# A change to a kernel

A Trainium2 kernel in raw Bass. Each change is traced through the code before it is run; then its result is given, and at the end why.

## The inputs

From the reference program:

~~~python
kernel_name = 'mk_early_fusion_d2_tok_img256_r4_55ae3b'
~~~

The reference program's inputs, by name, type and shape:

~~~text
x: float32 [16, 1, 96, 96]
txt: float32 [16, 128, 64]
L0_tok_W: float32 [7, 64]
L0_tok_b: float32 [64]
L0_ffn_attention_mask: float32 [8, 1, 1, 1024]
L0_ffn_wr: float32 [64, 1]
L0_ffn_br: float32 [1]
L0_ffn_w1: float32 [64, 256]
L0_ffn_b1: float32 [256]
L0_ffn_w2: float32 [256, 64]
L0_ffn_b2: float32 [64]
L1_attn_wq: float32 [1024, 64]
L1_attn_wkv: float32 [128, 64]
L1_attn_wo: float32 [64, 1024]
L1_attn_q_norm_w: float32 [64]
L1_attn_k_norm_w: float32 [64]
L1_ffn_router_w: float32 [32, 64]
L1_ffn_router_b: float32 [32]
L1_ffn_W1: float32 [32, 64, 16]
L1_ffn_b1: float32 [32, 16]
L1_ffn_W2: float32 [32, 16, 64]
L1_ffn_b2: float32 [32, 64]
~~~

## The kernel

This version passes the check below. Parts that the changes do not touch are left out, as marked.

~~~python
from contextlib import ExitStack
import concourse.bass as bass
from concourse import mybir
ALU = mybir.AluOpType
ACT = mybir.ActivationFunctionType
AX_X = mybir.AxisListType.X
F32 = mybir.dt.float32
F32R = mybir.dt.float32r
BF16 = mybir.dt.bfloat16
I32 = mybir.dt.int32
U32 = mybir.dt.uint32
P = 128
NB = 16
PAIRS = NB // 2
D = 64
HALF = 64
T = P + HALF
# ... lines 18 to 20 left out
NH = 16
# ... lines 22 to 25 left out
TOPK = T // 2 - 1
LN_EPS = 1e-5
RMS_EPS = 1.1920929e-07
NEG = -1e30
FAR = 2.0 ** 100
RSQRT_SEED = 0x5F3759DF
MASK_COLS = dict(mask01=128, mask2=192, b01=128, b21=64, b22=64, a01=128, a21=128, a22=128)
SHAPE_COLS = dict(ident=128, rope=192, iota=32, before=384, resize=32)
WEIGHT_COLS = dict(wo01=512, wo2=512, w1=256, w2=128, wr=128, br=1, b1=2, b2=64, qn=64, kn=64,
                   rout=32, rb=32, e1=512, e2=256, e2b=64, tok=64)
def offsets(cols):
    at, out = 0, {}
    for name, width in cols.items():
        out[name] = (at, at + width)
        at += width
    return out, at
# ... lines 42 to 79 left out
C_ORDER = ["E0", "E1", "V0", "E2", "V1", "E3", "V2", "E4", "V3", "X0", "E5", "X1", "V4", "E6", "V5", "wo0", "E7", "V6",
           "E8", "V7", "X2", "E9", "X3", "E10", "E11", "wo1", "E12", "V8", "E13", "V9", "V10", "X4", "X5", "wo2"]
D_ORDER = ["ln", "xT", "logits", "pick", "oneT", "h0", "h1", "h2", "h3", "out"]
B_ORDER = ["ln", "xs", "xT", "q00", "q01", "sq00", "q10", "sq01", "q11", "sq10", "q20", "sq11", "q21", "sq20", "kv", "sq21",
           "sqk", "rot0", "rot1", "rot2", "rotk", "rms", "mk", "kk", "kTh", "kTl", "m0", "hi0", "m1", "lo0"] \
    + [f"tq0{i}" for i in range(4)] + ["m2", "hi1", "lo1"] + [f"tq1{i}" for i in range(4)] + ["hi2", "lo2"] \
    + ["S0", "S1", "S2", "S3", "mT0", "S4", "S5", "S6", "S7", "mT1"] + [f"tq2{i}" for i in range(4)] \
    + [f"S{n}" for n in range(8, 16)] + ["mT2"]
A_ORDER = ["ln1", "xn1", "xT1", "s01", "s2", "ctx", "ln2", "xn2", "xT2", "route", "rank1", "h1a", "rank2", "h1b",
           "rank3", "y", "h"]
STREAMS = {"A": [("A", x) for x in A_ORDER],
           "B": [("B", x) for x in B_ORDER if x[0] != "S" and x[:2] != "mT"],
           "S": [("B", x) for x in B_ORDER if x[0] == "S" or x[:2] == "mT"],
           "E": [("C", x) for x in C_ORDER if x[0] == "E"],
# ... lines 94 to 131 stand in the diff
        return ((Pair(0, n), chunks[x]) for n in range(PAIRS) for x in STREAMS[stream] if x in chunks)
    streams = {name: steps(name) for name in STREAMS}
    for word in merge.split():
        for _ in range(int(word[1:] or 1)):
            pair, step = next(streams[word[0]])
            step(pair)
    assert all(next(rest, None) is None for rest in streams.values())
def early_fusion(nc, shapes, masks, weights, wqkv, images, txt, out):
    with ExitStack() as ctx:
        def sb(name, shape, dt=F32):
            return ctx.enter_context(nc.sbuf_tensor(name, shape, dt))
        def sem(name):
            return ctx.enter_context(nc.semaphore(name))
        bank = [ctx.enter_context(nc.psum_tensor(f"bank{n}", [P, 512], F32)) for n in range(8)]
        BANK_D, BANK_Q, BANK_S, BANK_A, BANK_E, BANK_O = 0, (1, 2), 3, 4, (5, 6), 7
        cst = sb("cst", [P, SHAPE_N])
        wts = sb("wts", [P, WEIGHT_N])
        def cs(name):
            if name in MASK_AT:
                return msk[:, MASK_AT[name][0]:MASK_AT[name][1]]
            return cst[:, SHAPE_AT[name][0]:SHAPE_AT[name][1]]
        def wt(name):
# ... lines 154 to 160 stand in the diff
        wq_lo = sb("wq_lo", [P, 1152], F32R)
        sh_l01 = sb("sh_l01", [P, P], F32R)
        sh_l21 = sb("sh_l21", [P, P], F32R)
        sh_l22 = sb("sh_l22", [P, P], F32R)
        sh_r01 = sb("sh_r01", [P, 2, NH, P], F32R)
        sh_r21 = sb("sh_r21", [P, 2, NH, HALF], F32R)
        sh_r22 = sb("sh_r22", [P, NH, HALF], F32R)
# ... lines 168 to 180 left out
        pA2 = h1T[:, 1, 0:T]
# ... lines 182 to 185 left out
        rt = sb("rt", [P, 2, T])
        wcol = sb("wcol", [P, NT])
        eq = sb("eq", [P, NT, T])
# ... lines 189 to 209 left out
        xs = ks[:, 0, :, :, :].rearrange("q t c d -> q t (c d)")
        qs = sb("qs", [P, NH, 2 * D], F32R)
        qT = [sb(f"qT{u}", [P, NT, NH, P], F32R) for u in range(2)]
        qT2 = [q[:, 2, :, :].rearrange("k h t -> k (h t)").rearrange("k (b h t) -> k b h t", b=2, h=NH) for q in qT]
        kh = [sb(f"kh{u}", [P, 2, T], F32R) for u in range(2)]
        kl = [sb(f"kl{u}", [P, 2, P], F32R) for u in range(2)]
        kp = [sb(f"kp{u}", [P, 2, 2, P], F32R) for u in range(2)]
        vx = [sb(f"vx{u}", [P, 2, D + 1]) for u in range(2)]
        vp = [sb(f"vp{u}", [P, 2, D + 1]) for u in range(2)]
        negm = sb("negm", [P, 48])
        mT = sb("mT", [80, P], F32R)
        p01 = sb("p01", [P, 3, 4, P])
        p21 = sb("p21", [P, 2, NH, HALF])
        p22 = sb("p22", [P, NH, HALF])
        rec = sb("rec", [P, 6])
        on = sb("on", [P, NH, D])
        oT = sb("oT", [P, NH // 2, P])
        early = q_sb[:, :, :, :].rearrange("q t h d -> q (t h d)")
        img = early[0:IMG, 0:NB * IMG].rearrange("r (b c) -> r b c", b=NB)
        z_sb = early[0:IMG, NB * IMG:NB * IMG + NB * 32]
# ... lines 230 to 254 left out
        s_pe, s_vec, mt_pe, mt_act = sem("s_pe"), sem("s_vec"), sem("mt_pe"), sem("mt_act")
# ... lines 256 to 265 left out
        def _(sp):
            sp.dma_start(cst[:, :], shapes).then_inc(ld_w, 16)
            sp.dma_start(img, images).then_inc(ld_img, 16)
            sp.dma_start(msk, masks).then_inc(ld_w, 16)
            sp.dma_start(w_raw, wqkv).then_inc(ld_w, 16)
            sp.dma_start(wts[:, :], weights).then_inc(ld_w, 16)
            tv = txt.rearrange("(p k) t d -> k t p d", k=2)
            for k in range(2):
                sp.dma_start(h0[64:128, :, k, :], tv[k, 0:64]).then_inc(ld_txt, 16)
                sp.dma_start(h0[64 * k:64 * k + 64, :, 2, :], tv[k, 64:128]).then_inc(ld_txt, 16)
            sp.wait_ge(tok_act, 2)
            sp.wait_ge(set_vec, SET_VEC)
            for m, (o_r, o_c) in enumerate([(0, 0), (1, 0), (0, 1), (1, 1), (3, 2), (2, 3), (3, 3)]):
                sp.dma_start(feat_ib[m:m + 1, :, :, :].rearrange("m i b j -> m i (b j)"),
                             f_sb[8 * o_r:8 * o_r + 8, o_c, :, :].rearrange("i b j -> i (b j)")).then_inc(feat_dma, 16)
            r01, r21, r22 = (r.bitcast(F32) for r in (sh_r01[:, :, :, :], sh_r21[:, :, :, :], sh_r22[:, :, :]))
            rows_of = mT[:, :].bitcast(F32)
            def m_rows(t):
                def f(pair):
                    done = m_row[t][pair.par]
                    sp.wait_ge(mt_act, pair.n * NT + t + 1)
                    if pair.n > 0:
                        sp.wait_ge(e_pe, (pair.n - 1) * 14 + (4, 8, 14)[t])
                    if t < 2:
                        sp.dma_start(r01[0:1, t, :, :], rows_of[32 * t:32 * t + 16, :]).then_inc(done, 16)
                        return
                    for b in range(2):
                        rows = rows_of[32 * t + 8 * b:32 * t + 8 * b + 8, :]
                        sp.dma_start(r21[127:128, b, :, :].rearrange("o h t -> o (h t)"), rows).then_inc(done, 16)
                        sp.dma_start(r22[64 * b:64 * b + 1, :, :].rearrange("o h t -> o (h t)"), rows).then_inc(done, 16)
                return f
            def store(pair):
                sp.wait_ge(d_vec, after(D_VEC, pair, "out"))
                o = o_sb[pair.par]
                two = out[part(pair.n * 2, 2), :, :]
                sp.dma_start(two[:, 0:P, :].rearrange("b t d -> t b d"), o[:, 0:2, :]).then_inc(stored[pair.par], 16)
                for k in range(2):
                    sp.dma_start(out[part(pair.n * 2 + k, 1), P:T, :].rearrange("b t d -> t b d"),
                                 o[64 * k:64 * k + 64, 2:3, :]).then_inc(stored[pair.par], 16)
            run_program(MERGE["sp"], {**{("B", f"mT{t}"): m_rows(t) for t in range(NT)}, ("D", "out"): store})
            for u in range(2):
                sp.wait_ge(stored[u], 16 * OUT_DMAS * PAIRS // 2)
# ... lines 308 to 310 left out
        def _(ve):
# ... lines 312 to 315 left out
                ve.wait_ge(set_vec, n_set[0])
            then_wait(ve.memset(feat_ib, 1.0))
            ve.wait_ge(set_pool, 1)
            for b in range(2):
                h = slice(64 * b, 64 * b + 64)
                ve.memset(xpad[h, b, D:D + 1], 1.0)
                for u in range(2):
# ... lines 323 to 329 stand in the diff
            ve.tensor_copy(sh_l21[:, :], cs("a21"))
            ve.tensor_copy(sh_l22[:, :], cs("a22"))
            ve.tensor_scalar(wqk[:, :], wt("qn"), float(D) ** -0.5, None, ALU.mult)
            then_wait(ve.tensor_copy(wq_hi[:, :], w_raw))
            ve.tensor_tensor(wqk[:, :], wqk[:, :], wt("kn"), ALU.mult)
            then_wait(ve.tensor_tensor(wq_lo[:, :], w_raw, wq_hi[:, :].bitcast(F32), ALU.subtract))
            for g in range(2):
                ve.wait_ge(tok_pe, 3 + g)
                ve.tensor_copy(h0[0:64, 4 * g:4 * g + 4, 0:2, :],
                               bank[BANK_E[g]][0:64, :].rearrange("t (p k d) -> t p k d", k=2, d=D)).then_inc(tok_vec, 1)
            ve.wait_ge(ld_txt, 64)
            ve.wait_ge(tok_vec, 2)
            def sums(src, buf, done):
                for t in range(NT):
                    ins = ve.bn_stats(buf[:, t, :], src[:, t, :])
# ... lines 345 to 349 left out
            def normalise(dst, src, mv, rs, done):
                for t in range(NT):
                    ins = ve.tensor_scalar(dst[:, t, 0:D], src[:, t, :], mv[:, t, 0:1], rs[:, t:t + 1],
# ... lines 353 to 355 left out
            bA = bank[BANK_A]
# ... lines 357 to 370 left out
            def a_ctx(p):
# ... lines 372 to 375 left out
                for t in range(NT):
                    ins = ve.scalar_tensor_tensor(hA[:, t, :], o[:, t, 0:D], recA[:, t:t + 1], hA[:, t, :],
                                                  ALU.mult, ALU.add)
# ... lines 379 to 388 left out
            before = cs("before").rearrange("q (k s) -> q k s", k=2)
            def a_rank1(p):
                ve.wait_ge(a_act, after(A_ACT, p, "route"))
                for t in range(2):
                    ve.tensor_tensor_reduce(junk[t], rt[:, t, 0:P], ident, 1.0, 0.0, ALU.mult, ALU.add,
                                            wcol[:, t:t + 1])
                ve.tensor_tensor_reduce(junk[2].rearrange("q (k s) -> q k s", k=2), rt[:, :, P:T],
                                        ident.rearrange("q (k s) -> q k s", k=2), 1.0, 0.0, ALU.mult, ALU.add,
# ... lines 397 to 411 left out
            def a_y(p):
                ve.wait_ge(a_pe, after(A_PE, p, "y"))
                ve.tensor_tensor(yA, bA[:, 0:NT * D].rearrange("q (t d) -> q t d", t=NT),
                                 wt("b2").unsqueeze(1).broadcast_to([P, NT, D]), ALU.add).then_inc(a_vec, 1)
# ... lines 416 to 418 left out
            def a_h(p):
# ... lines 420 to 423 left out
                ve.tensor_tensor(hB[p.par][:, :, :], hx[:, :, :], yA, ALU.add).then_inc(a_vec, 1)
# ... lines 425 to 436 left out
            rope = cs("rope").rearrange("q (t k c) -> q t k c", t=NT, k=2)
            angles = [rope[:, :, k, :].unsqueeze(3).broadcast_to([P, NT, D // 2, 2]) for k in range(2)]
            def b_q(t, k):
                def f(p):
# ... lines 441 to 443 left out
                    q = bank[BANK_Q[RING_Q.index(f"q{t}{k}") % 2]][:, :].rearrange("q (h i c) -> q h i c", h=8, c=2)
                    for dst, m in ((ta, 0), (tb, 1)):
                        ins = ve.tensor_tensor(dst[:, t, 8 * k:8 * k + 8, :].rearrange("q h (i c) -> q h i c", c=2), q,
                                               rope[:, t, m, :].unsqueeze(1).unsqueeze(3).broadcast_to([P, 8, D // 2, 2]),
# ... lines 448 to 450 left out
            def b_kv(p):
                ve.wait_ge(ring_pe, after(RING_Q, p, "kv"))
                b = bank[BANK_Q[RING_Q.index("kv") % 2]][:, 0:NT * 2 * D].rearrange("q (t n) -> q t n", t=NT)
                k = b[:, :, 0:D].rearrange("q t (i c) -> q t i c", c=2)
                for dst, m in ((ta, 0), (tb, 1)):
                    ins = ve.tensor_tensor(dst[:, :, NH, :].rearrange("q t (i c) -> q t i c", c=2), k, angles[m], ALU.mult)
                ins.then_inc(b_vec, 1)
            def b_sq(t, k):
                def f(p):
                    ve.wait_ge(ring_act, after(RING_Q, p, f"q{t}{k}") + 2)
                    ve.tensor_reduce(ssq[:, t, 8 * k:8 * k + 8], sq[:, k, :].rearrange("q (h d) -> q h d", h=8), AX_X,
                                     ALU.add).then_inc(b_vec, 1)
                return f
            def b_sqk(p):
                ve.wait_ge(ring_act, after(RING_Q, p, "kv") + 2)
                ve.tensor_reduce(ssq[:, :, NH], sq[:, 0, 0:NT * D].rearrange("q (t d) -> q t d", t=NT), AX_X,
                                 ALU.add).then_inc(b_vec, 1)
            def b_rms(p):
                ve.wait_ge(b_vec, after(B_VEC, p, "ssqk"))
                ve.tensor_scalar(nx[:, :], ssq[:, :, :].rearrange("q t h -> q (t h)"), 1.0 / D, RMS_EPS,
                                 ALU.mult, ALU.add).then_inc(b_vec, 1)
# ... lines 472 to 475 left out
                ve.tensor_scalar(ny[:, :].bitcast(I32), nu[:, :].bitcast(I32), -1.0, float(RSQRT_SEED),
                                 ALU.mult, ALU.add).then_inc(b_vec, 1)
                ve.wait_ge(b_vec, after(B_VEC, p, "seed"))
                for n in range(3):
# ... lines 480 to 483 left out
                    ve.scalar_tensor_tensor(ny[:, :], nu[:, :], 1.5, ny[:, :], ALU.add, ALU.mult).then_inc(b_vec, 1)
                    if n < 2:
                        ve.wait_ge(b_vec, after(B_VEC, p, f"n{n}"))
            def b_kk(p):
                ve.wait_ge(b_pool, after(B_POOL, p, "km"))
                k2 = kk[:, :, :].unsqueeze(2).broadcast_to([P, NT, 2, D])
                ve.tensor_copy(ks[:, 0, :, :, :], k2).then_inc(b_vec, 1)
                ve.wait_ge(b_vec, after(B_VEC, p, "khi"))
                ve.tensor_tensor(ks[:, 1, :, :, :], k2, ks[:, 0, :, :, :].bitcast(F32), ALU.subtract).then_inc(b_vec, 1)
# ... lines 493 to 505 stand in the diff
                lo, hi = PAIRS_OF_HEADS.get(v, (0, 2))
                w = 2 * (hi - lo)
                def f(p):
                    o = bank[BANK_O][:, 0:w * (D + 1)].rearrange("q (h d) -> q h d", h=w)
                    ve.wait_ge(o_pe, p.n * NV + v + 1)
                    ve.reciprocal(rec[:, 0:w], o[:, :, D]).then_inc(o_rec, 1)
                    ve.wait_ge(o_rec, p.n * NV + v + 1)
                    scale = rec[:, 0:w].unsqueeze(2).broadcast_to([P, w, D])
                    if v < 8:
                        ve.tensor_tensor(on[:, 4 * (v % 4):4 * (v % 4) + 4, :], o[:, :, 0:D], scale, ALU.mult).then_inc(o_vec, 1)
                    else:
                        ve.tensor_tensor(on2[:, lo:hi, :, :], o[:, :, 0:D].rearrange("q (h b) d -> q h b d", b=2),
                                         scale.rearrange("q (h b) d -> q h b d", b=2), ALU.mult).then_inc(o_vec, 1)
                return f
            def tile3(n, w):
                return bank[BANK_D][:, 0:n * w].rearrange("q (t d) -> q t d", t=n)
            def d_wo(p):
                ve.wait_ge(d_pe, after(D_PE, p, "y2"))
                ve.tensor_tensor(hC[:, :, :], tile3(NT, D), hB[p.par][:, :, :], ALU.add).then_inc(d_vec, 1)
# ... lines 525 to 533 left out
            def d_logits(p):
                ve.wait_ge(d_pe, after(D_PE, p, "logits"))
                ve.tensor_tensor(lg, tile3(NT, EXPERTS), wt("rb").unsqueeze(1).broadcast_to([P, NT, EXPERTS]),
                                 ALU.add).then_inc(d_vec, 1)
            def d_pick(p):
# ... lines 539 to 549 left out
                ve.tensor_tensor(one_hot, cs("iota").unsqueeze(1).broadcast_to([P, NT, EXPERTS]),
                                 ixf[:, :].unsqueeze(2).broadcast_to([P, NT, EXPERTS]), ALU.is_equal).then_inc(d_vec, 1)
                ve.wait_ge(d_vec, after(D_VEC, p, "onehot"))
                ve.tensor_scalar(off, one_hot, -1.0, None, ALU.add).then_inc(d_vec, 1)
            def d_out(p):
                ve.wait_ge(d_pe, after(D_PE, p, "out"))
                ve.scalar_tensor_tensor(o_sb[p.par][:, :, :], tile3(NT, D), 0.0, hC[:, :, :], ALU.max,
                                        ALU.add).then_inc(d_vec, 1)
            run_program(MERGE["ve"], {
                ("A", "ln1"): a_ln1, ("A", "xn1"): a_xn1, ("A", "ctx"): a_ctx, ("A", "ln2"): a_ln2, ("A", "xn2"): a_xn2,
                ("A", "rank1"): a_rank1, ("A", "rank2"): a_rank2, ("A", "rank3"): a_rank3, ("A", "y"): a_y, ("A", "h"): a_h,
# ... lines 561 to 563 left out
                **{("B", f"S{n}"): b_s(n) for n in range(16)},
                **{("C", f"V{v}"): c_v(v) for v in range(NV)},
# ... lines 566 to 568 left out
        def _(gp):
            gp.memset(xa[:, :, :], 1.0)
            gp.memset(xpad[:, :, :], 0.0)
            for u in range(2):
                gp.memset(vx[u][:, :, :], 1.0)
                gp.memset(vp[u][:, :, :], 0.0)
                gp.memset(kp[u][:, :, :, :].bitcast(F32), 0.0)
            gp.memset(ln_eps[:, :], LN_EPS)
            gp.memset(minus_half[:, :], -0.5).then_inc(set_pool, 1)
            gp.wait_ge(ld_w, 64)
# ... lines 579 to 582 left out
            def rstd(mv, rs, sem_pool, names, p, var):
                gp.tensor_tensor(rs[:, :], mv[:, :, 1], ln_eps[:, :], ALU.add).then_inc(sem_pool, 1)
                gp.wait_ge(sem_pool, after(names, p, var))
                gp.tensor_tensor(rs[:, :], rs[:, :], minus_half[:, :], ALU.pow).then_inc(sem_pool, 1)
            def a_ln1(p):
                gp.wait_ge(a_vec, after(A_VEC, p, "stats1"))
                rstd(mvA, rsA, a_pool, A_POOL, p, "var1")
            def a_ln2(p):
                gp.wait_ge(a_vec, after(A_VEC, p, "stats2"))
                rstd(mvA, rsA, a_pool, A_POOL, p, "var2")
            def a_hx(p):
                gp.wait_ge(a_vec, after(A_VEC, p, "xn2"))
                gp.tensor_tensor(hx[:, :, :], hA[:, :, :], xf[:, :, :], ALU.add).then_inc(a_pool, 1)
            def b_ln(p):
                gp.wait_ge(b_vec, after(B_VEC, p, "stats"))
# ... lines 598 to 601 left out
            def b_rot(t):
                def f(p):
                    gp.wait_ge(b_vec, after(B_VEC, p, f"r{t}1"))
                    rotate(*(x[:, t, 0:NH, :].rearrange("q h (i c) -> q (h i) c", c=2) for x in (ta, tb))).then_inc(b_pool, 1)
                return f
            def b_rotk(p):
                gp.wait_ge(b_vec, after(B_VEC, p, "rk"))
                a, b = (x[:, :, NH, :].rearrange("q t (i c) -> q t i c", c=2) for x in (ta, tb))
                gp.tensor_tensor(a[:, :, :, 0], a[:, :, :, 0], b[:, :, :, 1], ALU.subtract)
                gp.tensor_tensor(a[:, :, :, 1], a[:, :, :, 1], b[:, :, :, 0], ALU.add).then_inc(b_pool, 1)
                gp.wait_ge(b_pool, after(B_POOL, p, "rotk"))
# ... lines 613 to 615 left out
            def b_mk(p):
                gp.wait_ge(b_vec, after(B_VEC, p, "n2"))
                gp.wait_ge(b_pool, after(B_POOL, p, "kw"))
                gp.tensor_tensor(kk[:, :, :], kk[:, :, :], rms[:, :, NH].unsqueeze(2).broadcast_to([P, NT, D]),
                                 ALU.mult).then_inc(b_pool, 1)
            def b_m(t):
                def f(p):
                    gp.tensor_tensor(ta[:, t, 0:NH, :], ta[:, t, 0:NH, :],
                                     rms[:, t, 0:NH].unsqueeze(2).broadcast_to([P, NH, D]), ALU.mult).then_inc(b_pool, 1)
                return f
            def b_lo(t):
                def f(p):
                    gp.wait_ge(b_act, after(B_ACT, p, f"hi{t}"))
# ... lines 629 to 631 left out
            def d_ln(p):
                gp.wait_ge(d_vec, after(D_VEC, p, "stats"))
                rstd(mvD, rsD, d_pool, D_POOL, p, "var")
            gp.wait_ge(set_vec, SET_VEC)
# ... lines 636 to 640 left out
        def _(ac):
            def copy(dst, src):
                return ac.activation(dst, src, ACT.Copy)
            ac.wait_ge(ld_w, 64)
            copy(sh_r01[:, :, :, :].rearrange("j b h t -> j (b h) t"),
                 cs("b01").unsqueeze(1).broadcast_to([P, 2 * NH, P])).then_inc(set_act, 1)
            ac.wait_ge(tok_pe, 1)
            copy(z_sb, bank[BANK_E[0]][0:IMG, :]).then_inc(tok_act, 1)
            ac.wait_ge(tok_pe, 2)
            copy(f_sb, bank[BANK_E[1]][0:32, :].rearrange("m (b o j) -> m o b j", b=NB, j=8)).then_inc(tok_act, 1)
            ac.wait_ge(feat_dma, 16 * 7)
            copy(feat, feat_ib.rearrange("m i b j -> m b i j")).then_inc(tok_act, 1)
            ac.nop().then_inc(ring_act, 2)
            ac.nop().then_inc(e_act, 2)
            ac.wait_ge(set_pool, 2)
            bA, bD, bO = bank[BANK_A], bank[BANK_D], bank[BANK_O]
            def a_do(name, dst, src, func=ACT.Copy, **kw):
                def f(p):
                    ac.wait_ge(a_pe, after(A_PE, p, name[0]))
                    ac.activation(dst, src, func, **kw).then_inc(a_act, 1)
# ... lines 661 to 664 left out
            def unit(p, name):
                ac.wait_ge(ring_pe, after(RING_Q, p, name))
                return bank[BANK_Q[RING_Q.index(name) % 2]]
            def b_xt(p):
                copy(xsT[:, :], unit(p, "xT")[:, 0:PT].bitcast(F32R).bitcast(F32)).then_inc(ring_act, 1)
            def b_q(t, k):
                def f(p):
                    ac.wait_ge(b_vec, after(B_VEC, p, f"r{t}{k}"))
                    if t > 0:
                        ac.wait_ge(b_vec, after(B_VEC, p, f"ssq{t - 1}{k}"))
                    ac.activation(sq[:, k, :], unit(p, f"q{t}{k}")[:, :], ACT.Square).then_inc(ring_act, 1)
                return f
            def b_kv(p):
                b = unit(p, "kv")[:, 0:NT * 2 * D].rearrange("q (t n) -> q t n", t=NT)
                ac.wait_ge(b_vec, after(B_VEC, p, "rk"))
                copy(vx[p.par][:, :, 0:D], b[:, 0:2, D:2 * D])
                copy(vp[p.par][0:64, 0, 0:D], b[0:64, 2, D:2 * D])
                copy(vp[p.par][64:128, 1, 0:D], b[64:128, 2, D:2 * D])
                ac.wait_ge(b_vec, after(B_VEC, p, "ssq20"))
                ac.activation(sq[:, 0, 0:NT * D].rearrange("q (t d) -> q t d", t=NT), b[:, :, 0:D],
                              ACT.Square).then_inc(ring_act, 1)
            def b_hi(t):
                def f(p):
                    ac.wait_ge(b_pool, after(B_POOL, p, f"m{t}"))
                    copy(qs[:, :, 0:D], ta[:, t, 0:NH, :]).then_inc(b_act, 1)
                return f
            def b_kth(p):
# ... lines 692 to 694 left out
                copy(kh[u][:, :, 0:P], b[:, 0:2 * P].rearrange("k (b s) -> k b s", b=2))
                copy(kh[u][:, :, P:T], halves2)
                copy(kp[u][:, 0, 0, 0:64], b[:, 2 * P:2 * P + 64])
                copy(kp[u][:, 0, 1, 64:128], b[:, 2 * P + 64:3 * P]).then_inc(ring_act, 1)
            def b_ktl(p):
                b = unit(p, "kTl")
                u = p.par
                copy(kl[u][:, :, :].rearrange("k b s -> k (b s)"), b[:, 0:2 * P])
                copy(kp[u][:, 1, 0, 0:64], b[:, 2 * P:2 * P + 64])
                copy(kp[u][:, 1, 1, 64:128], b[:, 2 * P + 64:3 * P]).then_inc(ring_act, 1)
            def b_tq(t, i):
                def f(p):
                    b = unit(p, f"tq{t}{i}")[:, :]
                    if t < 2:
                        copy(qT[p.par][:, t, 4 * i:4 * i + 4, :].rearrange("k h t -> k (h t)"), b).then_inc(ring_act, 1)
                    else:
                        copy(qT2[p.par][:, :, 4 * i:4 * i + 4, :], b.rearrange("k (h b t) -> k b h t", h=4, b=2)) \
                            .then_inc(ring_act, 1)
                return f
            def b_mt(t):
                def f(p):
# ... lines 716 to 722 stand in the diff
                    dst = p01[:, n % 3, :, :]
                else:
                    buf, s, g = E_TILE2[n - 8]
                    dst = p21[:, s, 8 * g:8 * g + 8, :] if buf == "p21" else p22[:, 8 * g:8 * g + 8, :]
                def f(p):
                    if 3 <= n < 8:
                        ac.wait_ge(o_pe, p.n * NV + n - 2)
                    if n == 8:
                        ac.wait_ge(d_pe, p.n * len(D_PE))
                    ac.wait_ge(e_pe, p.n * 14 + n + 1)
                    ac.activation(dst.rearrange("s h t -> s (h t)"), bank[BANK_E[n % 2]][:, :], ACT.Exp).then_inc(e_act, 1)
                return f
            def c_x(n):
                dst = oT[:, 4 * (n % 2):4 * (n % 2) + 4, :]
                def f(p):
                    if n in (2, 4):
                        ac.wait_ge(d_pe, after(D_PE, p, f"y{n // 2 - 1}"))
                    ac.wait_ge(x_pe, p.n * 6 + n + 1)
                    copy(dst.rearrange("k h t -> k (h t)"), bO[:, :]).then_inc(x_act, 1)
                return f
            def d_do(name, dst, src, func=ACT.Copy):
                def f(p):
                    ac.wait_ge(d_pe, after(D_PE, p, name))
                    ac.activation(dst, src, func).then_inc(d_act, 1)
                return f
            run_program(MERGE["ac"], {
                ("A", "xT1"): a_do(["xT1"], xaT[:, :], bA[0:D, 0:PT]),
                ("A", "s01"): a_do(["s01"], pA01[:, :, :].rearrange("s b t -> s (b t)"), bA[:, 0:2 * T], ACT.Exp, scale=D ** -0.5),
                ("A", "s2"): a_do(["s2"], pA2[:, :], bA[:, 0:T], ACT.Exp, scale=D ** -0.5),
                ("A", "xT2"): a_do(["xT2"], xfT[:, :], bA[0:D, 0:PT]),
                ("A", "route"): a_do(["route"], rt[:, :, :].rearrange("q b t -> q (b t)"), bA[:, 0:2 * T], ACT.Identity,
                                     bias=wt("br")),
                ("A", "h1a"): a_h1(0), ("A", "h1b"): a_h1(1),
                ("B", "xT"): b_xt, **{("B", f"q{t}{k}"): b_q(t, k) for t in range(NT) for k in range(2)},
                ("B", "kv"): b_kv, **{("B", f"hi{t}"): b_hi(t) for t in range(NT)}, ("B", "kTh"): b_kth, ("B", "kTl"): b_ktl,
                **{("B", f"tq{t}{i}"): b_tq(t, i) for t in range(NT) for i in range(4)}, **{("B", f"mT{t}"): b_mt(t) for t in range(NT)},
                **{("C", f"E{n}"): c_e(n) for n in range(14)}, **{("C", f"X{n}"): c_x(n) for n in range(6)},
# ... lines 760 to 763 left out
        def _(pe):
            def mm(dst, lhsT, rhs, start, stop):
                return pe.matmul(dst, lhsT, rhs, start=start, stop=stop, skip_group_check=True)
            resize = cs("resize")[0:IMG, :]
            pe.wait_ge(ld_w, 64)
            pe.wait_ge(ld_img, 16)
            for b in range(NB):
                ins = mm(bank[BANK_E[0]][0:IMG, 32 * b:32 * b + 32], img[:, b, :], resize, True, True)
            ins.then_inc(tok_pe, 1)
            pe.wait_ge(tok_act, 1)
            for b in range(NB):
                ins = mm(bank[BANK_E[1]][0:32, 32 * b:32 * b + 32], z_sb[:, 32 * b:32 * b + 32], resize, True, True)
            ins.then_inc(tok_pe, 1)
            pe.wait_ge(tok_act, 3)
            for g in range(2):
                for b in range(8):
                    ins = mm(bank[BANK_E[g]][0:64, D * b:D * b + D],
# ... lines 781 to 785 left out
            bA, bD, bO, bS = bank[BANK_A], bank[BANK_D], bank[BANK_O], bank[BANK_S]
            def transposes(dst, srcs, eye, done):
                at = 0
                for s in srcs:
# ... lines 790 to 792 left out
                    ins = pe.transpose(dst[0:cols, at:at + rows], s, eye)
                    at += rows
                ins.then_inc(done, 1)
            def a_xt(src, wait, name):
# ... lines 797 to 817 left out
            def a_ctx(p):
                pe.wait_ge(a_act, after(A_ACT, p, "p2"))
                w = D + 1
                for b in range(2):
                    mm(bA[:, w * b:w * b + w], pA01[:, b, 0:P], xa[:, b, :], True, False)
                    mm(bA[:, w * b:w * b + w], pA2[:, 0:P], xpad[:, b, :], False, True)
                for b in range(2):
                    q = slice(64 * b, 64 * b + 64)
                    mm(bA[q, 2 * w:3 * w], pA01[:, b, P:T], xa[:, b, :], True, False)
                    ins = mm(bA[q, 2 * w:3 * w], pA2[:, P:T], xpad[:, b, :], False, True)
                ins.then_inc(a_pe, 1)
            def a_route(p):
                pe.wait_ge(a_act, after(A_ACT, p, "xT2"))
                for b in range(2):
                    c0, c1 = cols(b)
                    mm(bA[:, T * b:T * b + P], wt("wr")[0:D, :], xfT[:, c0], True, True)
                    ins = mm(bA[:, T * b + P:T * b + T], wt("wr")[0:D, :], xfT[:, c1], True, True)
                ins.then_inc(a_pe, 1)
            def a_h1(c):
                def f(p):
                    pe.wait_ge(a_act, after(A_ACT, p, ["route", "h1a"][c]))
                    mm(bA[:, 0:PT], wt("w1")[0:D, P * c:P * c + P], xfT[:, :], True, True).then_inc(a_pe, 1)
                return f
            def a_y(p):
                pe.wait_ge(a_act, after(A_ACT, p, "h1b"))
                w2 = wt("w2").rearrange("k (c d) -> k c d", c=2)
                for t in range(NT):
                    for c in range(2):
                        ins = mm(bA[:, D * t:D * t + D], h1T[:, c, P * t:P * t + P], w2[:, c, :], c == 0, c == 1)
                ins.then_inc(a_pe, 1)
            def unit(p, name):
                pe.wait_ge(ring_act, after(RING_Q, p, name))
                return bank[BANK_Q[RING_Q.index(name) % 2]]
# ... lines 851 to 853 left out
            def b_q(t, k):
                def f(p):
# ... lines 856 to 858 left out
                    mm(b[:, :], xsT[:, P * t:P * t + P], wq_hi[:, 512 * k:512 * k + 512], True, False)
                    mm(b[:, :], xsT[:, P * t:P * t + P], wq_lo[:, 512 * k:512 * k + 512], False, True).then_inc(ring_pe, 1)
                return f
            def b_kv(p):
                b = unit(p, "kv")
                for t in range(NT):
                    mm(b[:, P * t:P * t + P], xsT[:, P * t:P * t + P], wq_hi[:, 1024:1152], True, False)
                    ins = mm(b[:, P * t:P * t + P], xsT[:, P * t:P * t + P], wq_lo[:, 1024:1152], False, True)
# ... lines 867 to 881 left out
                return f
            def b_s(n):
                def f(p):
                    u = p.par
                    if n in (0, 4, 8):
                        pe.wait_ge(mt_act, p.n * NT + n // 4)
                    pe.wait_ge(s_vec, p.n * 16 + n)
# ... lines 889 to 905 stand in the diff
                def f(p):
                    pe.wait_ge(s_vec, p.n * 16 + (4, 8, 16)[t])
                    transposes(bS, [negm[:, 16 * t:16 * t + 16]], ident, mt_pe)
                return f
            def c_e(n):
                def f(p):
                    u = p.par
# ... lines 913 to 915 left out
                    b = bank[BANK_E[n % 2]][:, :]
                    if n < 8:
                        s, h = n // 4, slice(4 * (n % 4), 4 * (n % 4) + 4)
                        parts = [(sh_l01[:, :], sh_r01[:, s, h, :]), (kh[u][:, s, 0:P], qT[u][:, s, h, :]),
                                 (kl[u][:, s, :], qT[u][:, s, h, :])]
                    else:
# ... lines 922 to 924 left out
                        if buf == "p21":
                            parts = [(sh_l21[:, :], sh_r21[:, s, h, :]), (kh[u][:, s, 0:P], q[s]), (kl[u][:, s, :], q[s])]
# ... lines 927 to 929 left out
                    for i, (lhs, rhs) in enumerate(parts):
                        ins = mm(b, lhs, rhs, i == 0, i == len(parts) - 1)
                    ins.then_inc(e_pe, 1)
                return f
            def c_v(v):
                def f(p):
# ... lines 936 to 941 left out
                    if v < 8:
                        pe.wait_ge(e_act, p.n * 14 + v + 3)
                        for j in range(4):
                            ins = mm(bO[:, w * j:w * j + w], p01[:, v % 3, j, :], vx[u][:, v // 4, :], True, True)
                    else:
# ... lines 947 to 949 left out
                        for j in range(hi - lo):
                            h = slice(2 * (lo + j), 2 * (lo + j) + 2)
                            mm(bO[:, 2 * w * j:2 * w * j + 2 * w], p22[:, h, :].rearrange("s h t -> s (h t)"),
                               vp[u][:, :, :].rearrange("s b d -> s (b d)"), True, False)
                            for b in range(2):
                                at = w * (2 * j + b)
                                ins = mm(bO[:, at:at + w], p21[:, b, h, :].rearrange("s h t -> s (h t)"), vx[u][:, b, :],
# ... lines 957 to 959 left out
            def c_x(n):
                def f(p):
# ... lines 962 to 966 left out
                    transposes(bO, [s.rearrange("q h d -> q (h d)") for s in srcs], ident, x_pe)
# ... lines 968 to 998 left out
            def d_h(c):
                def f(p):
                    pe.wait_ge(d_act, after(D_ACT, p, ["oneT", "h0", "h1", "h2"][c]))
                    mm(bD[:, 0:PT], wt("e1")[:, P * c:P * c + P], xdT[:, :], True, True).then_inc(d_pe, 1)
                return f
            def d_out(p):
                pe.wait_ge(d_act, after(D_ACT, p, "h3"))
                e2 = wt("e2").rearrange("k (c d) -> k c d", c=4)
                for t in range(NT):
                    dst = bD[:, D * t:D * t + D]
# ... lines 1009 to 1023 left out
def haar_resize():
# ... lines 1025 to 1030 left out
    def resize(n):
        scale = n / 8
        at = (np.arange(8) + 0.5) * scale - 0.5
# ... lines 1034 to 1041 left out
    row, s, t64 = np.arange(P), np.arange(P), np.arange(HALF)
# ... lines 1043 to 1110 left out
~~~

## The check

Each version is built for the chip and then run in the instruction-level simulator with its race detector on. The run must end, and the outputs must be finite and agree with the reference within bounds. A version can fail by a data race, a semaphore race, a deadlock, NaN or inf, wrong values, a read of memory that it has not written, or a refusal by the build. The simulator fills memory that was never written with NaN and refuses most reads of bytes that still belong to an earlier tile.

## Change 1, to the kernel above

~~~diff
--- before.py
+++ after.py
@@ -94,38 +94,37 @@
            "V": [("C", x) for x in C_ORDER if x[0] != "E"],
            "D": [("D", x) for x in D_ORDER]}
 MERGE = {
-    "pe": "A10 B A B2 A B A B4 A3 B2 A2 B2 S B2 S A S B2 S B2 S A S E S B2 V B2 S B A S B2 S A S B E S B V E S B V S "
-          "E2 S V S B E S V E V S B V S E V3 A E A E2 V E2 B V B E V A V2 B2 A S B V S B V S A S V B2 S V B S B V S "
-          "E2 B S B V B S B D E S D V S A E V S A S V D A S B V S B V S D B S B D A S B D S B E D E V B E D V B A E2 "
-          "V2 A V E2 B V B E2 V A E V2 B2 A S B V S B V S A S V B2 S V B S B V S E2 B S B V B S B D E S D V S A E V "
-          "S A S V D A S B V S B V S D B S B D A S B D S B E D E V B E D V B A E2 V2 A V E2 B V B E2 V A E V2 B2 A S "
-          "B V S B V S A S V B2 S V B S B V S E2 B S B V B S B D E S D V S A E V S A S V D A S B V S B V S D B S B D "
-          "A S B D S B E D E V B E D V B A E2 V2 A V E2 B V B E2 V A E V2 B2 A S B V S B V S A S V B2 S V B S B V S "
-          "E2 B S B V B S B D E S D V S A E V S A S V D A S B V S B V S D B S B D A S B D S B E D E V B E D V B A E2 "
-          "V2 A V E2 B V B E2 V A E V2 B2 A S B V S B V S A S V B2 S V B S B V S E2 B S B V B S B D E S D V S A E V "
-          "S A S V D A S B V S B V S D B S B D A S B D S B E D E V B E D V B A E2 V2 A V E2 B V B E2 V A E V2 B2 A S "
-          "B V S B V S A S V B2 S V B S B V S E2 B S B V S B2 D V S D S B E S B V D S B D S B D E S B D V S B E S V "
-          "D E S V B E S V B D V E3 V2 B E V B E V E V E V2 B2 V S B2 V S V S V B S B2 V S B S2 E2 V B S B2 D S B D "
-          "S V S E D S E S V S D V S D V S D S V E S D S V E2 V D E V2 E2 V E V E2 V E V7 D8",
-    "ac": "A8 B A B A B6 A3 B3 A B5 A B4 S B A E B5 A S B2 E B E B E3 V B E V S E B2 A E A E4 B V B2 V E A B2 A B3 V "
-          "B S B2 V B2 E B2 E B2 D E S A E A D A B V2 B D B D B D S E B D E B E B A B E2 A E2 B V B E B V E A E B2 A "
-          "B3 V B S B2 V B2 E B2 E B2 D E S A E A D A B V2 B D B D B D S E B D E B E B A B E2 A E2 B V B E B V E A E "
-          "B2 A B3 V B S B2 V B2 E B2 E B2 D E S A E A D A B V2 B D B D B D S E B D E B E B A B E2 A E2 B V B E B V "
-          "E A E B2 A B3 V B S B2 V B2 E B2 E B2 D E S A E A D A B V2 B D B D B D S E B D E B E B A B E2 A E2 B V B "
-          "E B V E A E B2 A B3 V B S B2 V B2 E B2 E B2 D E S A E A D A B V2 B D B D B D S E B D E B E B A B E2 A E2 "
-          "B V B E B V E A E B2 A B3 V B S B2 V B2 E B2 E B2 D S B E D B D2 B E D B E V B D E V B E S B2 E3 B E B2 V "
-          "E2 V E B5 V2 B3 S B2 E2 B3 D B S E D E D2 V D V E D S E6 V E2 V E V2 D6",
-    "ve": "A11 B A B7 A B3 A B4 A B3 A6 B S A S4 B S V S2 B2 S B2 S V B S B S V A S B V S B S B A S B V B3 V A B2 V "
-          "A B V A2 V S V S V S A S2 V D S A2 S D S V A D B V S D S V B S V S2 B S B S B2 S B2 A B2 V B A B2 A V B2 "
-          "D B2 V B V A3 V S V S V S A S2 V D S A2 S D S V A D B V S D S V B S V S2 B S B S B2 S B2 A B2 V B A B2 A "
-          "V B2 D B2 V B V A3 V S V S V S A S2 V D S A2 S D S V A D B V S D S V B S V S2 B S B S B2 S B2 A B2 V B A "
-          "B2 A V B2 D B2 V B V A3 V S V S V S A S2 V D S A2 S D S V A D B V S D S V B S V S2 B S B S B2 S B2 A B2 V "
-          "B A B2 A V B2 D B2 V B V A3 V S V S V S A S2 V D S A2 S D S V A D B V S D S V B S V S2 B S B S B2 S B2 A "
-          "B2 V B A B2 A V B2 D B2 V B V A3 V S V S V S A S2 V D S A B S D V S B V D S D S B S V B S B2 S B V S B S "
-          "B2 S B2 V B5 V D B V4 S V S3 V D S D S V S2 D2 S V S2 V S V S4 V2 D V6 D5",
-    "gp": "A4 B3 A B2 A B5 A B5 A B2 A B7 D A B3 A B A B8 D A B3 A B A B8 D A B3 A B A B8 D A B3 A B A B8 D A B3 A B "
-          "A B8 D B11 D B D",
-    "sp": "S6 D S3 D S3 D S3 D S3 D S3 D S3 D2",
+    "pe": "A10 B A B2 A B2 A B3 A2 B2 A2 B2 A S B2 S2 B2 S B2 S A S A S B2 E S B2 S V S B S E S B S V B S B E2 S V S "
+          "B A E S V S B E2 S V B E V A V B E V3 E3 V E2 V A V B2 A V2 B2 A S B2 V S A V S A S B2 V B S B V S2 V S "
+          "B2 E B2 S E D V S E D S V E S E S V E B S E V B D S B V D E S V B D S V B D S V S B D A D B V B V A V A E "
+          "A V E V E B2 E V E2 V B2 A V S B2 V S A V S A B2 V S A S B2 S V S A E S B2 E S B V B S D E S V D E S V E "
+          "B E S V B D B S V D E S V B D S V B D S B V S D E S A D B V B V A V A E A V E V E B2 E V E2 V B2 A V S B2 "
+          "V S A V S A B2 V S A S B2 S V S A E S B2 E S B V B S D E S V D E S V E B E S V B D B S V D E S V B D S V "
+          "B D S B V S D E S A D B V B V A V A E A V E V E B2 E V E2 V B2 A V S B2 V S A V S A B2 V S A S B2 S V S A "
+          "E S B2 E S B V B S D E S V D E S V E B E S V B D B S V D E S V B D S V B D S B V S D E S A D B V B V A V "
+          "A E A V E V E B2 E V E2 V B2 A V S B2 V S A V S A B2 V S A S B2 S V S A E S B2 E S B V B S D E S V D E S "
+          "V E B E S V B D B S V D E S V B D S V B D S B V S D E S A D B V B V A V A E A V E V E B2 E V E2 V B2 A V "
+          "S B2 V S A V S A B2 V S A S B2 S V S A E S B2 E S B V B S D E S V S D E B S E S V B2 D S E V D S V B D V "
+          "S B V D S B V S D E D B V B V E2 V E3 V E2 V B2 V2 B2 V S B2 V S V S V B S B2 S B S V S B2 E B2 S V D E S "
+          "D V S E S E D S V S D V S D V S D S V D S E S D S V E2 V3 E2 V E2 V E2 V E V7 D8",
+    "ac": "A8 B A B2 A B5 A2 B3 A2 B9 S B A2 B2 E B2 S B E B E B E B A E B E2 S V B V B E B E6 V A V B3 A B2 A B3 A "
+          "B2 V S B3 V B2 E B2 D E S E4 B E D V B D B V D E B D S D A B4 A2 E V E V E B3 E3 B2 A B3 A V A B2 V S A "
+          "B3 E B2 E B2 S D E3 B E D V D B E V B D B D2 E S A B4 A2 E V E V E B3 E3 B2 A B3 A V A B2 V S A B3 E B2 E "
+          "B2 S D E3 B E D V D B E V B D B D2 E S A B4 A2 E V E V E B3 E3 B2 A B3 A V A B2 V S A B3 E B2 E B2 S D E3 "
+          "B E D V D B E V B D B D2 E S A B4 A2 E V E V E B3 E3 B2 A B3 A V A B2 V S A B3 E B2 E B2 S D E3 B E D V D "
+          "B E V B D B D2 E S A B4 A2 E V E V E B3 E3 B2 A B3 A V A B2 V S A B3 E B2 E B2 S D E2 B E D E B D V B D V "
+          "B D S D B E B3 E5 V E2 V B8 V2 B3 S B4 E B2 D E S E2 D3 V D V D E S E6 V E2 V E V2 D6",
+    "ve": "A11 B A B14 A B A B A B A5 S B A S2 A S2 B S3 V S2 B S V B S B S B S V B S B S V B5 A V B2 A V B2 V A V B "
+          "A2 V S A V S V S A S3 V D S A D S B V A S V S D B S V D S V B S B S B2 S V B S A B V B3 D B4 V B2 V B A3 "
+          "V2 S V S A S A S A S V D S A S D A S B V A S V D B S V D S V B S B S B2 S V B S A S B V B3 D B4 V B2 V B "
+          "A3 V2 S V S A S A S A S V D S A S D A S B V A S V D B S V D S V B S B S B2 S V B S A S B V B3 D B4 V B2 V "
+          "B A3 V2 S V S A S A S A S V D S A S D A S B V A S V D B S V D S V B S B S B2 S V B S A S B V B3 D B4 V B2 "
+          "V B A3 V2 S V S A S A S A S V D S A S D A S B V A S V D B S V D S V B S B S B2 S V B S A S B V B3 D B4 V "
+          "B2 V B A3 V2 S V S A S A S A S V D S A S D A S B V S B S V S D2 S V B S V B S B2 S V B S B V B3 D B4 V B2 "
+          "V B V2 S V S4 V D S D S V S D2 S V S V S V S5 D V8 D5",
+    "gp": "A4 B5 A B3 A B3 A B6 A B3 A B4 D B A B7 A B2 A B2 D B A B7 A B2 A B2 D B A B7 A B2 A B2 D B A B7 A B2 A "
+          "B2 D B A B7 A B2 A B2 D B12 D2",
+    "sp": "S6 D S3 D S3 D S3 D S3 D S3 D S2 D S D",
 }
 def run_program(merge, chunks):
     def steps(stream):
@@ -154,7 +153,6 @@
             return wts[:, WEIGHT_AT[name][0]:WEIGHT_AT[name][1]]
         ident = cs("ident")
         ident_r = sb("ident_r", [P, P], F32R)
-        ident_b = sb("ident_b", [P, P], BF16)
         mask01 = sb("mask01", [P, P], BF16)
         mask2 = sb("mask2", [P, T], BF16)
         wq_hi = sb("wq_hi", [P, 1152], F32R)
@@ -323,7 +321,6 @@
                     ve.memset(vp[u][h, b, D:D + 1], 1.0)
             ve.wait_ge(ld_w, 64)
             ve.tensor_copy(ident_r[:, :], ident)
-            ve.tensor_copy(ident_b[:, :], ident)
             ve.tensor_copy(mask01[:, :], cs("mask01"))
             ve.tensor_copy(mask2[:, :], cs("mask2"))
             ve.tensor_copy(sh_l01[:, :], cs("a01"))
@@ -493,13 +490,12 @@
             def b_s(n):
                 def f(p):
                     ve.wait_ge(s_pe, p.n * 16 + n + 1)
-                    if n < 8:
-                        src = bank[BANK_S][:, :].rearrange("q (h s) -> q h s", h=4)
-                        dst = negm[:, 4 * n:4 * n + 4]
-                    else:
-                        src = bank[BANK_S][:, 0:2 * T].rearrange("q (h s) -> q h s", h=2)
-                        dst = negm[:, 32 + 2 * (n - 8):34 + 2 * (n - 8)]
-                    ve.tensor_reduce(dst, src, AX_X, ALU.max, negate=True).then_inc(s_vec, 1)
+                    heads, keys, at = (4, P, 4 * n) if n < 8 else (2, T, 32 + 2 * (n - 8))
+                    for j in range(heads):
+                        s = bank[BANK_S][:, keys * j:keys * j + keys]
+                        ins = ve.tensor_tensor_reduce(s, s, mask01[:, :] if n < 8 else mask2[:, :], 1.0, 2.0 * NEG, ALU.add, ALU.max,
+                                                      negm[:, at + j:at + j + 1])
+                    ins.then_inc(s_vec, 1)
                 return f
             on2 = on[:, :, :].rearrange("q (b h) d -> q h b d", b=2)
             def c_v(v):
@@ -716,7 +712,7 @@
                     ac.wait_ge(mt_pe, p.n * NT + t + 1)
                     if p.n > 0:
                         ac.wait_ge(m_row[t][(p.n - 1) % 2], ((p.n - 1) // 2 + 1) * (16 * M_DMAS[t]))
-                    copy(mT[32 * t:32 * t + 16, :], bank[BANK_S][0:16, 0:P]).then_inc(mt_act, 1)
+                    ac.activation(mT[32 * t:32 * t + 16, :], bank[BANK_S][0:16, 0:P], ACT.Copy, scale=-1.0).then_inc(mt_act, 1)
                 return f
             def c_e(n):
                 if n < 8:
@@ -889,17 +885,15 @@
                     if n < 8:
                         t, i = n // 4, n % 4
                         pe.wait_ge(ring_act, after(RING_Q, p, f"tq{t}{i}") + 2)
-                        mm(bS[:, :], ident_b[:, :], mask01[:, :].unsqueeze(1).broadcast_to([P, 4, P]), True, False)
                         for j in range(4):
-                            ins = mm(bS[:, P * j:P * j + P], qT[u][:, t, 4 * i + j, :], kh[u][:, t, 0:P], False, j == 3)
+                            ins = mm(bS[:, P * j:P * j + P], qT[u][:, t, 4 * i + j, :], kh[u][:, t, 0:P], True, True)
                     else:
                         b, i = (n - 8) // 4, n % 4
                         pe.wait_ge(ring_act, after(RING_Q, p, f"tq2{i}") + 2)
-                        mm(bS[:, 0:2 * T], ident_b[:, :], mask2[:, :].unsqueeze(1).broadcast_to([P, 2, T]), True, False)
                         for j in range(2):
                             h = 4 * i + 2 * j
                             ins = mm(bS[:, T * j:T * j + T], qT2[u][:, b, h:h + 2, :].rearrange("k h t -> k (h t)"), kh[u][:, b, :],
-                                     False, j == 1)
+                                     True, True)
                     ins.then_inc(s_pe, 1)
                 return f
             def b_mt(t):
~~~

### Trace

1. The diff, hunk by hunk.
 - `MERGE`: new interleavings for pe, ac, ve, gp and sp. Chunk bodies and the order inside each stream stay.
 - `ident_b` is removed, both the [128,128] BF16 tensor and its VectorE copy.
 - ve `b_s`: one `tensor_reduce(..., negate=True)` becomes 4 or 2 in-place `tensor_tensor_reduce` on `BANK_S`, reading `mask01`/`mask2` and writing `negm` columns. `s_vec` gets one increment.
 - ac `b_mt`: Copy with `scale=-1.0` from `BANK_S` into `mT`.
 - pe `b_s`: the mask matmul goes, and each score matmul is now `True, True`.

2. Merge totals. `run_program` asserts that every stream ends.
 - sp: S is 6+15+2+1 = 24 = 3·8, and D is 8.
 - gp: A is 9+15 = 24. B is 24+60+12 = 96 = 12·8, as in the old string (24+60+12). D is 5+1+2 = 8.
 - The long strings are checked at head and tail below, not totalled.

3. Could the new sp tail `S2 D S D` hang? The store of pair 6 now comes before the `mT2` DMAs of pair 7. Those DMAs feed E8(7) on PE.
 - PE's tail is `... D S E S D S V E2 V3 E2 V E2 V E2 V E V7 D8`. Counted backwards, E13 is alone, then E11-12, E9-10, E7-8, E5-6.
 - The last `D8` is pair 7, so pair 6's `out` precedes E8(7).
 - On ve, `S5 D V8 D5` holds five D per pair, as each period does. The lone D is pair 6's `out`, and it follows the last S.
 - That D waits for PE's D `out`. After it, PE has 14 V-stream items (1+3+1+1+1+7), which begin at V4. The ve `V8` is V4..V10 plus the last V-stream item, so both sides cut at one place. No cycle forms here.

4. Could the gp tail `D B12 D2` hang? D(6) waits behind all of B(7), including `lo2`. PE's D(6) must not precede a B(7) unit that `lo2` needs.
 - Backwards from `D8`, PE's eight earlier D items begin at the `D` in `E B2 S V D E S`. No B follows it, so B(7) is complete on PE first.
 - On ac, the D items before the final `D6` are `D E S E2 D3 V D V D`, six of them, also after the last B. The order is acyclic.

5. Do buffers guarded only by PE order survive? ac `b_kv` overwrites `vx[p.par]` after `ring_pe`, with no wait on V of pair p-2. Safety needs V(0) before kv(2) on PE.
 - PE units of B: xT, six q, kv, kTh, kTl, twelve tq = 22 per pair, so kv(2) is B item 52.
 - In the new head, V item 1 falls after B22, item 13 after B30, item 16 after B36, item 20 after B40. Item 20 is `wo2`(0).
 - V(0) is therefore issued 12 B items early. The Trainium skill's TensorE page says that matmuls start and complete in program order, so kv's `ring_pe` covers those reads. `kh` and `qT` of pair 2 are rewritten later still, and the period repeats. The order holds at the head.

6. PE `b_s`, n=0. Four matmuls write columns 0:128, 128:256, 256:384 and 384:512 with `start=True`. Does the clear of the whole bank's bits spoil an earlier column block? The PSUM page says bits are cleared, not data, and no later matmul accumulates on these columns. For n=8, j=0 and 1 write 0:192 and 192:384 of `bS`, within the 2 KiB bank. Nothing is lost.

7. ve `b_s`, operands. `s` is FP32 PSUM, both input and output. The mask is BF16 in SBUF. The engine thus has one PSUM tensor input and writes a 4-byte dtype. Each element is read and rewritten at its own address.
 - Shapes: [128,128] with `mask01` [P,P], or [128,192] with `mask2` [P,T]. All start at partition 0.
 - The argument order matches `a_rank1`: out, in0, in1, scale, scalar, op0, op1, accumulator.

8. Is the value right? Before, identity times mask put mask[q,s] under every head, and the reduce gave -max. Now `s + mask` is formed in FP32 and folded by max from `2.0 * NEG` = -2e30. If masked entries are near `NEG`, the seed lies below them; the mask contents are left out. Any live score exceeds -2e30, so the seed cannot win a row that has one. The value is finite in FP32.
 - Columns: n=7, j=3 gives 28+3 = 31. n=8, j=0 gives 32, and n=15, j=1 gives 47, inside the 48 of `negm`. They match the old slices.

9. Sign. `negm` now holds +max. Its printed reader is PE `b_mt`, transposing `negm[:, 16 * t:16 * t + 16]` into `bS`. ac then applies `scale=-1.0`, which ScalarE computes as scale·in before the function, so `mT` holds -max again. The DMAs read rows of `mT` as before. The sign flips exactly once.

10. Bank 3 ownership. PE S0 writes, then `s_pe`. ve runs its four in-place operations, and the last increments `s_vec`. PE S1 waits `p.n * 16 + 1`. Do the three operations without an increment escape that wait? VectorE is a strict FIFO and the last one carries the increment, so PE's write follows all four.
 - `mT0`: PE waits `s_vec` ≥ 16n+4, transposes, and ac reads after `mt_pe`. S4 waits `mt_act` ≥ 3n+1, S8 ≥ 3n+2, and S0 of the next pair ≥ 3(n+1). ve's new writes come after `s_pe`, so they never meet ac's read in the bank.
 - `negm` reuse: S0(p+1) on ve follows PE's S0(p+1), which follows `mt_act` and so the transposes of pair p. The write-after-read is ordered.

11. Same-engine neighbours on ve. Consecutive operations touch disjoint PSUM columns and disjoint `negm` columns, so none reads what its predecessor wrote. The masks are copied in setup. A `then_wait` on `wq_hi` and one on `wq_lo` lie between those copies and S0. Both new reads close.

12. Removal of `ident_b`. Its copy carried no increment, so `SET_VEC` is unaffected, and both printed matmuls that used it are gone. PE no longer reads the masks. SBUF shrinks by 256 bytes per partition. Uses in omitted lines cannot be seen.

13. Weighing. The arithmetic, sign, columns and bank handoffs all close. The riskiest new access is VectorE's write into `BANK_S`, closed by `pe.wait_ge(s_vec, p.n * 16 + n)`. What remains is a miscount or a lost implicit order in the middle of the long merges, where the checked head and tail show slack. The forecast is a pass.

Verdict before the run: it passes the check (chance of passing: 83 in 100).

### Result

The version passed the check. It also gave the right result on a Trainium2 chip.

## Why change 1 passed

A near version failed with a data race:

~~~text
RaceCondition: Single-core race (core 0)
WRITE(junkS) without proper synchronization with prior op WRITE(junkS) which is DVE instruction #166, but this WRITE is only synchronized with DVE instructions through #162.
Prior Instruction I-438 : DVE TENSOR_TENSOR_REDUCE_ADD_MAX wait:S[s_pe]>=1 out=[dt.bfloat16@junkS_set:[[192, 128], [1, 128]], dt.float32@negm_set:[[48, 128], [1, 1]]] in=[dt.float32@bank3_set:[[512, 128], [1, 128]], dt.float32@cst_set:[[768, 128], [1, 128]], -300000000000000000000000000000000000000, 1] isa_opcode=174 verify=True op_name=TENSOR_TENSOR_REDUCE_ADD_MAX rd1_en=True subdim=0 shape=CustomDveShape.TTSS imm2=0.0 row=2 perf_max=0 stateful=False 
[cut]
~~~

From that version to this one (the hunks that bear on the fault; 5 others are left out):

~~~diff
--- before.py
+++ after.py
@@ -218,6 +216,4 @@
         vp = [sb(f"vp{u}", [P, 2, D + 1]) for u in range(2)]
         negm = sb("negm", [P, 48])
-        junkS = sb("junkS", [P, T], BF16)
-        junkS2 = junkS
         mT = sb("mT", [80, P], F32R)
         p01 = sb("p01", [P, 3, 4, P])
@@ -496,16 +491,9 @@
                 def f(p):
                     ve.wait_ge(s_pe, p.n * 16 + n + 1)
-                    if n < 8:
-                        src = bank[BANK_S][:, :].rearrange("q (h s) -> q h s", h=4)
-                        dst = negm[:, 4 * n:4 * n + 4]
-                    else:
-                        src = bank[BANK_S][:, 0:2 * T].rearrange("q (h s) -> q h s", h=2)
-                        dst = negm[:, 32 + 2 * (n - 8):34 + 2 * (n - 8)]
-                    if n < 8:
-                        for j in range(4):
-                            ins = ve.tensor_tensor_reduce(junkS[:, 0:P], src[:, j, :], ident, 1.0, -3e38, ALU.add, ALU.max, dst[:, j:j + 1])
-                    else:
-                        for j in range(2):
-                            ins = ve.tensor_tensor_reduce(junkS2[:, :], src[:, j, :], cs("before")[:, 0:T], 1.0, -3e38, ALU.add, ALU.max, dst[:, j:j + 1])
+                    heads, keys, at = (4, P, 4 * n) if n < 8 else (2, T, 32 + 2 * (n - 8))
+                    for j in range(heads):
+                        s = bank[BANK_S][:, keys * j:keys * j + keys]
+                        ins = ve.tensor_tensor_reduce(s, s, mask01[:, :] if n < 8 else mask2[:, :], 1.0, 2.0 * NEG, ALU.add, ALU.max,
+                                                      negm[:, at + j:at + j + 1])
                     ins.then_inc(s_vec, 1)
                 return f
~~~

The risky point is in VectorE `b_s`: four (or two) back-to-back `tensor_tensor_reduce` instructions, where only the last increments `s_vec`. Each also writes a full elementwise output.

The near version sent those outputs to one scratch tensor: `junkS[:, 0:P]` for n < 8, and `junkS2[:, :]`, the same tensor, for the rest. The message reports an unsynchronized WRITE(junkS) after a prior WRITE(junkS). The prior one, I-438, has `wait:S[s_pe]>=1` and reads bank3, so it is the j=0 operation of S0. The later instruction is cut; likely it is j=1 of the same chunk, since no wait separates the two. The message's rule is that VectorE's queue order does not order two writes to the same bytes.

Here the output is `s = bank[BANK_S][:, keys * j:keys * j + keys]`. Each j gets its own columns, and `negm[:, at + j:at + j + 1]` gets its own column, so no pair inside a chunk overlaps. Between chunks, `pe.wait_ge(s_vec, p.n * 16 + n)` and then `ve.wait_ge(s_pe, p.n * 16 + n + 1)` close the loop through PE.

The values hold too. The mask add moved to VectorE, the scores use `True, True` on disjoint columns, and the dropped `negate=True` is repaid by `scale=-1.0`.

The Trainium skill documents stale same-engine reads after writes but does not rule on two writes. Harm from the never-read `junkS` on the chip is not run.

The trace in hindsight. The forecast was right. Step 11 decided it, with step 10: consecutive operations touch disjoint PSUM and `negm` columns, and the `s_vec`/`s_pe` pair orders the chunks. The recounts agree: gp B 24+60+12, 22 ring units per pair with kv(2) at 52, 14 V-stream items after PE's last lone D, last `negm` column 47. Step 8 rested on mask contents that are left out, and step 11 partly on `then_wait`, whose definition is left out. Step 2 left the long merges untotalled. The passing run settles those totals, the middle of the merges and the mask values, and the chip result was right as well.

To carry over. When one reduction is split into several VectorE instructions that each also write an elementwise output, check that every such output has its own bytes or a semaphore wait or an explicit drain between the writes, even for scratch that nothing reads; the checker does not accept VectorE's queue order.
